# A change to a kernel

A Trainium2 kernel in raw Bass. Each change is traced through the code before it is run; then its result is given, and at the end why.

## The inputs

From the reference program:

~~~python
kernel_name = 'mk_lm_tower_d1_tok_ids1024_r4_ae53a8'
~~~

The reference program's inputs, by name, type and shape:

~~~text
x: int32 [16, 128]
mask_BS_i1_0: int32 [16, 128]
L0_tok_emb: float32 [28, 256]
L0_tok_pca_lookup: float32 [28, 20]
L0_tok_proj_w: float32 [20, 256]
L0_tok_proj_b: float32 [256]
L0_tok_fus_w: float32 [512, 256]
L0_tok_fus_b: float32 [256]
L0_tok_ln_g: float32 [256]
L0_tok_ln_b: float32 [256]
L0_attn_Wq: float32 [256, 256]
L0_attn_Wv: float32 [256, 256]
L0_attn_q_norm_w: float32 [16, 16]
L0_attn_v_norm_w: float32 [16, 16]
L0_ffn_w1: float32 [1024, 256]
L0_ffn_conv_w: float32 [1024, 1, 3]
L0_ffn_conv_b: float32 [1024]
L0_ffn_w2: float32 [256, 1024]
~~~

## The kernel

This version passes the check below. Parts that the changes do not touch are left out, as marked.

~~~python
import concourse.bass as bass
from concourse import mybir
from contextlib import ExitStack
F32 = mybir.dt.float32
F16 = mybir.dt.float16
I32 = mybir.dt.int32
I8 = mybir.dt.int8
ALU = mybir.AluOpType
ACT = mybir.ActivationFunctionType
AX = mybir.AxisListType
B, T, D = 16, 128, 256
V, PCA = 28, 20
NH, DH = 16, 16
HID = 1024
U = 2
NP = B // U
KC = D // 128
NJ = HID // 128
C = T // 2
NG = 4
EPS = 1e-5
RMS_EPS = 1e-8
# ... lines 23 to 25 left out
def lm_tower_kernel(nc, ids, mask, embT, pcaT, projwT, projb, fusw, fusb, ln_g, ln_b,
                    wqT, wvT, qw, vw, w1T, convw, convb, w2T, out):
    ctx = ExitStack()
    with ctx:
        def sb(name, shape, dt=F32):
            return ctx.enter_context(nc.sbuf_tensor(name, shape, dt))
        def pb(name):
            return ctx.enter_context(nc.psum_tensor(name, [128, 512], F32))
        def sem(name):
            return ctx.enter_context(nc.semaphore(name))
# ... lines 36 to 42 stand in the diff
        feat = sb("feat", [64, B * T])
        embT_s = sb("embT_s", [128, KC, V])
# ... lines 45 to 51 stand in the diff
        table = sb("table", [64, 2 * D])
# ... lines 53 to 55 left out
        vw_b = sb("vw_b", [128, D])
        qw_s = sb("qw_s", [128, KC])
        wq_s = sb("wq_s", [128, KC, D])
        wv_s = sb("wv_s", [128, KC, D])
        w1_s = sb("w1_s", [128, KC * HID])
        w2_s = sb("w2_s", [128, NJ * D])
# ... lines 62 to 67 left out
        cw_s = sb("cw_s", [128, NJ, 3])
        cw_x = sb("cw_x", [128, NJ, 3])
        cb_s = sb("cb_s", [128, NJ])
        ident = sb("ident", [128, 128])
        ident16 = sb("ident16", [128, 128], F16)
# ... lines 73 to 75 left out
        heads = sb("heads", [128, 8])
        parity = sb("parity", [128, 2])
# ... lines 78 to 84 stand in the diff
        ssf = sb("ssf", [128, U])
        var0 = sb("var0", [128, U])
        rstd0 = sb("rstd0", [128, U])
        bst = sb("bst", [128, U, 6])
        mv1 = sb("mv1", [128, U, 2])
        var1 = sb("var1", [128, U])
        rstd1 = sb("rstd1", [128, U])
        shift1 = sb("shift1", [128, U])
        X = sb("X", [128, U, D])
        XT = sb("XT", [128, KC, U, T])
        KM = sb("KM", [128, KC * U * 2, 2, C])
        QT = sb("QT", [128, KC, U, T])
# ... lines 97 to 113 stand in the diff
        var2 = sb("var2", [128, U])
# ... lines 115 to 123 left out
        xsT = sb("xsT", [128, 2 * U * KC * 128], F16)
# ... lines 125 to 138 left out
        PA = [pb("PA0"), pb("PA1")]
        PS = [pb("PS0"), pb("PS1")]
        PO = pb("PO")
        HB = [pb("PH0"), pb("PH1")]
        PY = pb("PY")
        def hidps(j):
            return HB[j % 2][:, 0:U * T]
        def stream(g, u):
            return h[:, bass.ds(g * (U * D) + u * D, D)]
# ... lines 148 to 150 left out
        ld_ids, ld_tab, ld_tab2, ld_att, ld_w1, ld_w2, ld_small = (sem(n) for n in (
# ... lines 152 to 178 stand in the diff
            "h_ps", "tap1_ok", "tap0_ok", "conv_ok", "silu_ok"))
        mx_c, mx_ok, mt_ps = sem("mx_c"), sem("mx_ok"), sem("mt_ps")
        b_c = sem("b_c")
        rb_ps, rb_ok, hs_ok, hq_ok, y_ps, y_ok, out_done = (sem(n) for n in (
            "rb_ps", "rb_ok", "hs_ok", "hq_ok", "y_ps", "y_ok", "out_done"))
        def wait(eng, s, value):
            if not (isinstance(value, int) and value <= 0):
                eng.wait_ge(s, value)
        def pipeline(eng, step):
            def pair(n):
# ... lines 189 to 195 left out
        def first(g):
            return 0 if isinstance(g, int) and g == 0 else None
        def on(stage, g, *part):
            if g is not None:
                stage(g, *part)
# ... lines 201 to 231 stand in the diff
                wait(sp, s_ps, 4 * g)
                sp.sem_inc(sp_seen, 1)
                wait(sp, qt_ok, g + 1)
                sp.sem_inc(sp_seen, 1)
                if isinstance(g, int) and g == 0:
                    wait(sp, vd_zero, 2)
# ... lines 238 to 250 left out
            def store(g):
                wait(sp, y_ok, g + 1)
                sp.dma_start(out[bass.ds(g * U, U), :, :].rearrange("b t d -> t b d"),
# ... lines 254 to 259 stand in the diff
            pipeline(sp, step)
            sp.wait_ge(out_done, 16 * NP)
        @block.gpsimd
        def _(pool):
            nc.gpsimd.iota(rowi[:, :], pattern=[[0, 1]], base=0, channel_multiplier=1).then_inc(pool_c, 1)
            nc.gpsimd.memset(tri128[:, :], 1.0).then_inc(pool_c, 1)
            nc.gpsimd.memset(ident[:, :], 1.0).then_inc(pool_c, 1)
            nc.gpsimd.memset(heads[:, :], 1.0).then_inc(pool_c, 1)
# ... lines 268 to 281 stand in the diff
            nc.gpsimd.memset(VD[:, :, :, :], 0.0).then_inc(vd_zero, 1)
# ... lines 283 to 312 stand in the diff
                    wait(pool, rb_ok, g + 1)
# ... lines 314 to 318 left out
            def add_tap(g, c):
                wait(pool, conv_ok, 8 * g + 2 * c + 2)
                part = hid[:, 2 * c:2 * c + 2, :, 1:T]
                nc.gpsimd.tensor_tensor(part, part, tap[:, c % 2, :, :, 0:T - 1], ALU.add).then_inc(tap0_ok, 1)
            def step(a, b, c, d):
# ... lines 324 to 327 left out
                on(quantise, d, 2)
# ... lines 329 to 357 stand in the diff
            def normalise(g):
                wait(act, shift1_ok, g + 1)
                wait(act, state_ps, g)
                for u in range(U):
                    ins = nc.scalar.activation(X[:, u, :], stream(g, u), ACT.Identity,
# ... lines 363 to 368 stand in the diff
                    ins = nc.scalar.activation(KM[:, :, r, :], PA[0][:, :].rearrange("p (n m) -> p n m", m=C),
                                               ACT.Copy, scale=parity[:, r:r + 1])
# ... lines 371 to 377 stand in the diff
                if isinstance(g, int) and g == 0:
                    wait(act, ld_att, 64)
                wait(act, qt_ps, g + 1)
                wait(act, qp_ok, 64 * g)
# ... lines 382 to 399 stand in the diff
                nc.scalar.activation(xs[:, 0, u, :], xq8[:, u, :], ACT.Copy, scale=adeq[:, u:u + 1]
                                     ).then_inc(xs_hi, 1)
# ... lines 402 to 408 stand in the diff
                wait(act, h_ps, 8 * g + j + 1)
                wait(act, hs_ok, 4 * g + j // 2 - 3)
                nc.scalar.activation(hid[:, j, :, :].rearrange("p u t -> p (u t)"), hidps(j), ACT.Identity,
                                     bias=cb_s[:, j:j + 1], scale=cw_x[:, j, 1:2])
# ... lines 413 to 467 left out
                on(take_xs, b)
# ... lines 469 to 484 stand in the diff
                             start=True, stop=True).then_inc(tab_ps, 1)
# ... lines 486 to 494 stand in the diff
            def transpose_x(g):
                wait(pe, x_ok, g + 1)
                for k in range(KC):
                    for u in range(U):
# ... lines 499 to 529 stand in the diff
                bank = PS[k]
# ... lines 531 to 537 stand in the diff
                        bank[:, b * 256:(b + 1) * 256],
                        KM[:, (k * U + u) * 2 + b, :, :].rearrange("p r m -> p (r m)"),
                        QP[:, k * U + u, :, b * C:(b + 1) * C],
                        start=True, stop=True)
# ... lines 542 to 548 stand in the diff
                        v = Vn[0:C, u, :].rearrange("p (r g e) -> p g r e", r=2, g=2 * NG)
                        ins = nc.tensor.matmul(PO[:, at:at + 128], X[0:C, u, k * 128:(k + 1) * 128],
                                               v[:, NG * k:NG * k + NG, :, :], start=True, stop=True)
                ins.then_inc(state_ps, 1)
            def attend(g, u, k):
                wait(pe, st_ok, 4 * g + 2 * u + k + 1)
# ... lines 555 to 558 left out
                for b in range(2):
# ... lines 560 to 562 left out
                    for r in range(NG):
                        hp = NG * k + r
                        v = VD[:, u, b, :].rearrange("p (r n) -> p r n", r=2)[:, :, hp * DH:(hp + 1) * DH]
                        ins = nc.tensor.matmul(
                            PO[b * C:(b + 1) * C, to + 32 * r:to + 32 * r + 32],
                            ST[k][:, (b * NG + r) * C:(b * NG + r + 1) * C], v,
                            start=(b == 0), stop=(b == 0 or r == NG - 1), skip_group_check=True)
# ... lines 570 to 579 stand in the diff
                            ins = nc.tensor.transpose(dst[:, h, u, k, :], xs[:, h, u, k * 128:(k + 1) * 128],
                                                      ident16[:, :])
                ins.then_inc(xst_ps, 1)
            def hidden(g, j):
# ... lines 584 to 588 left out
                for n, (h, k) in enumerate((h, k) for k in range(KC) for h in range(2)):
                    ins = nc.tensor.matmul(hidps(j), w1q[:, k, j * 128:(j + 1) * 128], xsT_v[:, h, :, k, :],
# ... lines 591 to 617 left out
            def step(a, b, c, d):
# ... lines 619 to 632 left out
                on(hidden, c, 3)
# ... lines 634 to 641 stand in the diff
                on(hidden, c, 7)
                on(weight_sums, first(a))
                on(turn_max, c)
                on(transpose_xs, b)
# ... lines 646 to 719 stand in the diff
                                        wmean[:, 0:1], 1.0 / XS, ALU.mult, ALU.mult).then_inc(w_ok, 1)
            def embed(g):
                wait(dve, rstd0_ok, g + 1)
                for u in range(U):
                    nc.vector.scalar_tensor_tensor(out=stream(g, u), in0=PA[u][:, D:2 * D], scalar=rstd0[:, u:u + 1],
                                                   in1=lnb_b[:, :], op0=ALU.mult, op1=ALU.add).then_inc(h1_ok, 1)
            def moments1(g):
                wait(dve, h1_ok, 2 * g + 2)
# ... lines 728 to 734 stand in the diff
                    nc.vector.bn_aggr(mv1[:, u, :], bst[:, u, :]).then_inc(mv1_ok, 1)
            def shift(g):
                wait(dve, rstd1_ok, g + 1)
                wait(dve, x_ok, g)
                nc.vector.scalar_tensor_tensor(out=shift1[:, :], in0=mv1[:, :, 0], scalar=-1.0, in1=rstd1[:, :],
# ... lines 740 to 774 stand in the diff
                nc.vector.tensor_tensor(BD[:, :, :], PO[:, :].rearrange("p (n c) -> p n c", c=128),
                                        bdmask[:, None, :].to_broadcast([128, U * KC, 128]), ALU.mult
                                        ).then_inc(bd_ok, 1)
            def mask_scores(g, u, k):
                wait(dve, s_ps, 4 * g + 2 * u + k + 1)
                wait(dve, av_ps, 4 * g + 2 * u + k - 1)
# ... lines 781 to 797 stand in the diff
                    nc.vector.bn_aggr(mv2[:, u, :], bst2[:, u, :]).then_inc(mv2_ok, 1)
            def normalise2(g):
                wait(dve, rstd2_ok, g + 1)
                for u in range(U):
                    nc.vector.tensor_scalar(xn[:, u, :], stream(g, u), mv2[:, u, 0:1],
                                            rstd2[:, u:u + 1], ALU.subtract, ALU.mult).then_inc(xn_ok, 1)
# ... lines 804 to 863 left out
            def step(a, b, c, d):
# ... lines 865 to 872 left out
# ... lines 873 to 882 stand in the diff
# ... lines 883 to 886 left out
# ... lines 887 to 901 stand in the diff
_INS = ["ids", "mask", "embT", "pcaT", "projwT", "projb", "fusw", "fusb", "ln_g", "ln_b",
        "wqT", "wvT", "qw", "vw", "w1T", "convw", "convb", "w2T"]
# ... lines 904 to 935 left out
~~~

## The check

Each version is built for the chip and then run in the instruction-level simulator with its race detector on. The run must end, and the outputs must be finite and agree with the reference within bounds. A version can fail by a data race, a semaphore race, a deadlock, NaN or inf, wrong values, a read of memory that it has not written, or a refusal by the build. The simulator fills memory that was never written with NaN and refuses most reads of bytes that still belong to an earlier tile. The race detector takes semaphore waits and drains, with what follows from them, as order. Queue order serves between TensorE's matmuls and transposes, except in the row-tile case below; on another engine it does not order a compute instruction's write after an earlier compute instruction's read, whatever the distance. It also counts as data races, when nothing orders them, two engines on one PSUM bank and 32-partition quadrant, reads included; two matmuls from different row tiles of one tiling mode into one bank and quadrant; and two Pool instructions in which different Q7 cores both read or both write the same 16 partitions, the cores being counted from each operand's start partition. A wait on an engine's compute instruction covers its earlier compute instructions. Most reads of SBUF or PSUM bytes last written under another tensor's name are refused, padding included.

## Change 1, to the kernel above

~~~diff
--- before.py
+++ after.py
@@ -36,7 +36,6 @@
         ids_b = sb("ids_b", [128, 512], I32)
         mask_b = sb("mask_b", [128, 512], I32)
         onehot = sb("onehot", [128, 512])
-        maskf = sb("maskf", [128, 512])
         hits = sb("hits", [128, 512])
         wsum = sb("wsum", [128, 512])
         wlen = sb("wlen", [128, 512])
@@ -45,7 +44,6 @@
         pcaT_s = sb("pcaT_s", [PCA, V])
         projwT_s = sb("projwT_s", [128, KC, PCA])
         projb_s = sb("projb_s", [128, KC])
-        projb_w = sb("projb_w", [128, KC, V])
         fusw_s = sb("fusw_s", [128, 2 * KC, D])
         fusb_s = sb("fusb_s", [1, D])
         pf_s = sb("pf_s", [PCA, D])
@@ -78,7 +76,7 @@
         bdmask = sb("bdmask", [128, 128])
         rowi = sb("rowi", [128, 1], I32)
         rowv = sb("rowv", [128, 1])
-        neghalf = sb("neghalf", [128, U])
+        neghalf = sb("neghalf", [128, 32])
         epsf = sb("epsf", [128, U])
         feat_p = sb("feat_p", [64, U * T])
         sq_junk = sb("sq_junk", [128, D])
@@ -97,17 +95,19 @@
         QP = sb("QP", [128, KC * U, NG, T])
         Qsq = sb("Qsq", [128, KC, U, T])
         Vsq = sb("Vsq", [128, U * D])
-        ss = sb("ss", [128, 64])
-        ssv = sb("ssv", [128, 64])
-        sneg = sb("sneg", [128, 64])
-        rsq = sb("rsq", [128, 64])
-        rr = sb("rr", [128, 64])
+        ssv = sb("ssv", [128, 32])
+        ssve = sb("ssve", [128, 32])
+        sneg = sb("sneg", [128, 32])
+        rsq = sb("rsq", [128, 32])
+        rrv = sb("rrv", [128, 32])
+        ssq = sb("ssq", [128, 32])
+        rrq = sb("rrq", [128, 32])
+        rrw = sb("rrw", [128, U, NH, DH])
         Vn = sb("Vn", [128, U, D])
         VD = sb("VD", [128, U, 2, D])
         BD = sb("BD", [128, U * KC, 128])
         ST = [sb(f"ST{k}", [128, 512]) for k in range(KC)]
         o1 = sb("o1", [128, U * D])
-        o2 = sb("o2", [128, U * D])
         h = sb("h", [128, B * D])
         bst2 = sb("bst2", [128, U, 6])
         mv2 = sb("mv2", [128, U, 2])
@@ -152,27 +152,29 @@
             "ld_ids", "ld_tab", "ld_tab2", "ld_att", "ld_w1", "ld_w2", "ld_small"))
         pool_c = sem("pool_c")
         dve_c = sem("dve_c")
+        row_c = sem("row_c")
         rows_ok = sem("rows_ok")
         feat_ok = sem("feat_ok")
         pf_ps, pf_ok, tab_ps, tab_ok = sem("pf_ps"), sem("pf_ok"), sem("tab_ps"), sem("tab_ok")
-        projb_ok = sem("projb_ok")
+        ld_pf, ident16_ok = sem("ld_pf"), sem("ident16_ok")
         wabs_ok, wsum_ps, w_ok = sem("wabs_ok"), sem("wsum_ps"), sem("w_ok")
-        vd_zero = sem("vd_zero")
+        vd_zero, mask_ok = sem("vd_zero"), sem("mask_ok")
         featp_ok = sem("featp_ok")
-        fused_ps, ssf_ok, rstd0_v, rstd0_ok = sem("fused_ps"), sem("ssf_ok"), sem("rstd0_v"), sem("rstd0_ok")
-        h1_ok, bn1_ok, mv1_ok, rstd1_v, rstd1_ok = (sem(n) for n in (
-            "h1_ok", "bn1_ok", "mv1_ok", "rstd1_v", "rstd1_ok"))
+        fused_ps, ssf_ok, rstd0_ok = sem("fused_ps"), sem("ssf_ok"), sem("rstd0_ok")
+        h1_ok, bn1_ok, mv1_ok, rstd1_ok = (sem(n) for n in (
+            "h1_ok", "bn1_ok", "mv1_ok", "rstd1_ok"))
         shift1_ok, rnd_ok = sem("shift1_ok"), sem("rnd_ok")
         bn1_seen, bn2_seen, sp_seen = sem("bn1_seen"), sem("bn2_seen"), sem("sp_seen")
+        var0_ok, var1_ok, var2_ok = sem("var0_ok"), sem("var1_ok"), sem("var2_ok")
         x_ok, xt_ps, xt_ok, km_ok = sem("x_ok"), sem("xt_ps"), sem("xt_ok"), sem("km_ok")
         qt_ps, v_ps, qt_ok, qsq_ok, vsq_ok = sem("qt_ps"), sem("v_ps"), sem("qt_ok"), sem("qsq_ok"), sem("vsq_ok")
-        ssq_ps, ss_ok = sem("ssq_ps"), sem("ss_ok")
-        rr_c = sem("rr_c")
+        ssq_ps, ssv_ok, ssq_ok, rrq_ok, rrw_ok = (sem(n) for n in ("ssq_ps", "ssv_ok", "ssq_ok", "rrq_ok", "rrw_ok"))
+        rrv_c = sem("rrv_c")
         qp_ok, vn_ok, vd_ok = sem("qp_ok"), sem("vn_ok"), sem("vd_ok")
         state_ps, bd_ok, s_ps, st_ok, av_ps = sem("state_ps"), sem("bd_ok"), sem("s_ps"), sem("st_ok"), sem("av_ps")
-        o1_ok, o2_ok, h2_ok = sem("o1_ok"), sem("o2_ok"), sem("h2_ok")
-        bn2_ok, mv2_ok, rstd2_v, rstd2_ok, xn_ok = (sem(n) for n in (
-            "bn2_ok", "mv2_ok", "rstd2_v", "rstd2_ok", "xn_ok"))
+        o1_ok, h2_ok = sem("o1_ok"), sem("h2_ok")
+        bn2_ok, mv2_ok, rstd2_ok, xn_ok = (sem(n) for n in (
+            "bn2_ok", "mv2_ok", "rstd2_ok", "xn_ok"))
         a_c = sem("a_c")
         xq_ok, xs_hi, xs_ok, xst_ps, xst_ok = (sem(n) for n in ("xq_ok", "xs_hi", "xs_ok", "xst_ps", "xst_ok"))
         h_ps, tap1_ok, tap0_ok, conv_ok, silu_ok = (sem(n) for n in (
@@ -201,31 +203,38 @@
         block = ctx.enter_context(nc.Block())
         @block.sync
         def _(sp):
-            for q in range(4):
-                sp.dma_start(ids_b[32 * q:32 * q + 32, :],
-                             ids[4 * q:4 * q + 4, :].rearrange("b t -> (b t)").partition_broadcast(32)
-                             ).then_inc(ld_ids, 16)
-                sp.dma_start(mask_b[32 * q:32 * q + 32, :],
-                             mask[4 * q:4 * q + 4, :].rearrange("b t -> (b t)").partition_broadcast(32)
-                             ).then_inc(ld_ids, 16)
+            for dst, src in ((ids_b, ids), (mask_b, mask)):
+                for q in range(4):
+                    sp.dma_start(dst[32 * q:32 * q + 32, :],
+                                 src[4 * q:4 * q + 4, :].rearrange("b t -> (b t)").partition_broadcast(32)
+                                 ).then_inc(ld_ids, 16)
+            sp.dma_start(wv_s[:, :, :], wvT.rearrange("(k p) n -> p k n", p=128)).then_inc(ld_att, 16)
             sp.dma_start(wq_s[:, :, :], wqT.rearrange("(k p) n -> p k n", p=128)).then_inc(ld_att, 16)
-            sp.dma_start(wv_s[:, :, :], wvT.rearrange("(k p) n -> p k n", p=128)).then_inc(ld_att, 16)
             sp.dma_start(qw_s[:, :], qw).then_inc(ld_att, 16)
             sp.dma_start(vw_b[:, :], vw.partition_broadcast(128)).then_inc(ld_att, 16)
-            sp.wait_ge(rows_ok, 1)
-            for q in range(4):
-                sp.dma_start(feat[0:32, 512 * q:512 * q + 512], onehot[32 * q:32 * q + 32, :]).then_inc(feat_ok, 16)
-                sp.dma_start(feat[32:64, 512 * q:512 * q + 512], wsum[32 * q:32 * q + 32, :]).then_inc(feat_ok, 16)
-            sp.dma_start(w1_s[:, :].rearrange("p (k n) -> p k n", k=KC),
-                         w1T.rearrange("(k p) n -> p k n", p=128)).then_inc(ld_w1, 16)
-            sp.dma_start(w2_s[:, :].rearrange("p (j n) -> p j n", j=NJ),
-                         w2T.rearrange("(j p) n -> p j n", p=128)).then_inc(ld_w2, 16)
-            sp.dma_start(cw_s[:, :, :], convw).then_inc(ld_small, 16)
-            sp.dma_start(cb_s[:, :], convb).then_inc(ld_small, 16)
+            def gather_features(_):
+                sp.wait_ge(rows_ok, 2)
+                for q in range(4):
+                    sp.dma_start(feat[0:32, 512 * q:512 * q + 512], onehot[32 * q:32 * q + 32, :]
+                                 ).then_inc(feat_ok, 16)
+                    sp.dma_start(feat[32:64, 512 * q:512 * q + 512], wsum[32 * q:32 * q + 32, :]
+                                 ).then_inc(feat_ok, 16)
+            def load_ffn(_):
+                sp.dma_start(w1_s[:, :].rearrange("p (k n) -> p k n", k=KC),
+                             w1T.rearrange("(k p) n -> p k n", p=128)).then_inc(ld_w1, 16)
+                sp.dma_start(w2_s[:, :].rearrange("p (j n) -> p j n", j=NJ),
+                             w2T.rearrange("(j p) n -> p j n", p=128)).then_inc(ld_w2, 16)
+                sp.dma_start(cw_s[:, :, :], convw).then_inc(ld_small, 16)
+                sp.dma_start(cb_s[:, :], convb).then_inc(ld_small, 16)
             def features(g):
+                if isinstance(g, int) and g == 0:
+                    wait(sp, rows_ok, 1)
+                    sp.dma_start(feat_p[0:32, :], onehot[0:32, 0:U * T]).then_inc(featp_ok, 16)
+                    sp.dma_start(feat_p[32:64, :], wsum[0:32, 0:U * T]).then_inc(featp_ok, 16)
+                    return
                 wait(sp, fused_ps, 2 * g)
                 sp.sem_inc(sp_seen, 1)
-                if isinstance(g, int) and g == 0:
+                if isinstance(g, int) and g == 1:
                     wait(sp, feat_ok, 128)
                 sp.dma_start(feat_p[:, :], feat[:, bass.ds(g * (U * T), U * T)]).then_inc(featp_ok, 16)
             def spread_q(g):
@@ -254,6 +263,8 @@
                              y[:, :, :]).then_inc(out_done, 16)
             def step(a, b, c, d):
                 on(features, a)
+                on(load_ffn, first(a))
+                on(gather_features, first(a))
                 on(spread_q, a)
                 on(store, d)
                 on(spread_v, a)
@@ -268,14 +279,15 @@
             nc.gpsimd.memset(ones[:, :], 1.0).then_inc(pool_c, 1)
             nc.gpsimd.memset(neghalf[:, :], -0.5).then_inc(pool_c, 1)
             nc.gpsimd.memset(epsf[:, :], EPS).then_inc(pool_c, 1)
-            pool.wait_ge(pool_c, 7)
+            nc.gpsimd.memset(table[:, :], 0.0).then_inc(pool_c, 1)
+            pool.wait_ge(pool_c, 8)
             nc.gpsimd.affine_select(out=ident[:, :], in_=ident[:, :], compare_op=ALU.is_equal, fill=0.0,
                                     base=0, pattern=[[-1, 128]], channel_multiplier=1).then_inc(pool_c, 1)
             nc.gpsimd.affine_select(out=tri128[:, :], in_=tri128[:, :], compare_op=ALU.is_ge, fill=0.0,
                                     base=0, pattern=[[1, 128]], channel_multiplier=-1).then_inc(pool_c, 1)
             nc.gpsimd.affine_select(out=heads[:, :], in_=heads[:, :], compare_op=ALU.is_ge, fill=0.0,
                                     base=0, pattern=[[-16, 8]], channel_multiplier=1).then_inc(pool_c, 1)
-            pool.wait_ge(pool_c, 10)
+            pool.wait_ge(pool_c, 11)
             nc.gpsimd.affine_select(out=heads[:, :], in_=heads[:, :], compare_op=ALU.is_ge, fill=0.0,
                                     base=15, pattern=[[16, 8]], channel_multiplier=-1).then_inc(pool_c, 1)
             nc.gpsimd.memset(QP[:, :, :, :], 0.0).then_inc(vd_zero, 1)
@@ -283,30 +295,37 @@
             def inv_root0(g):
                 wait(pool, ssf_ok, 2 * g + 2)
                 wait(pool, h1_ok, 2 * g)
-                nc.gpsimd.tensor_tensor(var0[:, :], ssf[:, :], epsf[:, :], ALU.add).then_inc(rstd0_v, 1)
-                wait(pool, rstd0_v, g + 1)
+                nc.gpsimd.tensor_tensor(var0[:, :], ssf[:, :], epsf[:, :], ALU.add).then_inc(var0_ok, 1)
+                wait(pool, var0_ok, g + 1)
                 nc.gpsimd.tensor_tensor(rstd0[:, :], var0[:, :], neghalf[:, 0:U], ALU.pow).then_inc(rstd0_ok, 1)
             def inv_root1(g):
                 wait(pool, mv1_ok, 2 * g + 2)
                 wait(pool, x_ok, g)
-                nc.gpsimd.tensor_tensor(var1[:, :], mv1[:, :, 1], epsf[:, :], ALU.add).then_inc(rstd1_v, 1)
-                wait(pool, rstd1_v, g + 1)
+                nc.gpsimd.tensor_tensor(var1[:, :], mv1[:, :, 1], epsf[:, :], ALU.add).then_inc(var1_ok, 1)
+                wait(pool, var1_ok, g + 1)
                 nc.gpsimd.tensor_tensor(rstd1[:, :], var1[:, :], neghalf[:, 0:U], ALU.pow).then_inc(rstd1_ok, 1)
-            def residual(g):
+            def inv_roots_q(g):
                 if isinstance(g, int) and g == 0:
                     wait(pool, ld_att, 64)
-                wait(pool, o1_ok, g + 1)
-                nc.gpsimd.tensor_tensor(o2[:, :].rearrange("p (u d) -> p u d", u=U),
-                                        o1[:, :].rearrange("p (u d) -> p u d", u=U),
-                                        vw_b[:, None, :].to_broadcast([128, U, D]), ALU.mult).then_inc(o2_ok, 1)
-                wait(pool, o2_ok, g + 1)
-                pair = h[:, bass.ds(g * (U * D), U * D)]
-                nc.gpsimd.tensor_tensor(pair, pair, o2[:, :], ALU.add).then_inc(h2_ok, 1)
+                wait(pool, ssq_ok, g + 1)
+                nc.gpsimd.tensor_tensor(rrq[:, :], ssq[:, :], neghalf[:, :], ALU.pow).then_inc(rrq_ok, 1)
+            def weigh_roots(g):
+                wait(pool, rrq_ok, g + 1)
+                wait(pool, o1_ok, 2 * g)
+                nc.gpsimd.tensor_tensor(rrw[:, :, :, :],
+                                        rrq[:, :].rearrange("p (u h) -> p u h", u=U)[:, :, :, None]
+                                        .to_broadcast([128, U, NH, DH]),
+                                        vw_b[:, :].rearrange("p (h e) -> p h e", h=NH)[:, None, :, :]
+                                        .to_broadcast([128, U, NH, DH]), ALU.mult).then_inc(rrw_ok, 1)
+            def residual(g, u):
+                wait(pool, o1_ok, 2 * g + u + 1)
+                nc.gpsimd.tensor_tensor(stream(g, u), stream(g, u), o1[:, u * D:(u + 1) * D], ALU.add
+                                        ).then_inc(h2_ok, 1)
             def inv_root2(g):
                 wait(pool, mv2_ok, 2 * g + 2)
                 wait(pool, xn_ok, 2 * g)
-                nc.gpsimd.tensor_tensor(var2[:, :], mv2[:, :, 1], epsf[:, :], ALU.add).then_inc(rstd2_v, 1)
-                wait(pool, rstd2_v, g + 1)
+                nc.gpsimd.tensor_tensor(var2[:, :], mv2[:, :, 1], epsf[:, :], ALU.add).then_inc(var2_ok, 1)
+                wait(pool, var2_ok, g + 1)
                 nc.gpsimd.tensor_tensor(rstd2[:, :], var2[:, :], neghalf[:, 0:U], ALU.pow).then_inc(rstd2_ok, 1)
             def quantise(g, c):
                 if c == 0:
@@ -329,29 +348,33 @@
                 on(add_tap, c, 1)
                 on(inv_root1, a)
                 on(quantise, d, 3)
-                on(residual, b)
+                on(inv_roots_q, a)
+                on(weigh_roots, a)
+                on(residual, b, 0)
+                on(residual, b, 1)
                 on(add_tap, c, 2)
                 on(inv_root2, b)
                 on(add_tap, c, 3)
             pipeline(pool, step)
         @block.scalar
         def _(act):
+            for dst, src in ((fusw_s[:, :, :], fusw.rearrange("(k p) n -> p k n", p=128)),
+                             (projwT_s[:, :, :], projwT.rearrange("(k p) f -> p k f", p=128))):
+                act.dma_start(dst, src).then_inc(ld_pf, 16)
             for dst, src in ((embT_s[:, :, :], embT.rearrange("(k p) v -> p k v", p=128)),
-                             (fusw_s[:, :, :], fusw.rearrange("(k p) n -> p k n", p=128)),
-                             (projwT_s[:, :, :], projwT.rearrange("(k p) f -> p k f", p=128)),
                              (projb_s[:, :], projb),
                              (fusb_s[:, :], fusb),
                              (pcaT_s[:, :], pcaT)):
                 act.dma_start(dst, src).then_inc(ld_tab, 16)
             act.dma_start(lng_b[:, :], ln_g.partition_broadcast(64)).then_inc(ld_tab2, 16)
             act.dma_start(lnb_b[:, :], ln_b.partition_broadcast(128)).then_inc(ld_tab2, 16)
+            act.wait_ge(pool_c, 9)
+            nc.scalar.activation(ident16[:, :], ident[:, :], ACT.Copy).then_inc(ident16_ok, 1)
             act.wait_ge(pf_ps, 1)
             nc.scalar.activation(pf_s[:, :], PA[0][0:PCA, 0:D], ACT.Copy).then_inc(pf_ok, 1)
-            act.wait_ge(pool_c, 8)
-            nc.scalar.activation(ident16[:, :], ident[:, :], ACT.Copy).then_inc(pf_ok, 1)
             def squares0(g, u):
                 wait(act, fused_ps, 2 * g + u + 1)
-                wait(act, rstd0_v, g)
+                wait(act, rstd0_ok, g)
                 wait(act, ssf_ok, 2 * g + u)
                 nc.scalar.activation(sq_junk[:, :], PA[u][:, 0:D], ACT.Square, scale=D ** -0.5,
                                      accum_out=ssf[:, u:u + 1]).then_inc(ssf_ok, 1)
@@ -363,6 +386,8 @@
                                                bias=shift1[:, u:u + 1], scale=rstd1[:, u:u + 1])
                 ins.then_inc(x_ok, 1)
             def split_parity(g):
+                if isinstance(g, int) and g == 0:
+                    wait(act, mask_ok, 1)
                 wait(act, xt_ps, g + 1)
                 wait(act, s_ps, 4 * g)
                 for r in range(2):
@@ -371,7 +396,7 @@
                 ins.then_inc(km_ok, 1)
             def take_xt(g):
                 wait(act, xt_ps, g + 1)
-                wait(act, v_ps, g)
+                wait(act, qt_ps, g)
                 nc.scalar.activation(XT[:, :, :, :].rearrange("p k u t -> p (k u t)"), PA[0][:, :],
                                      ACT.Copy).then_inc(xt_ok, 1)
             def take_q(g):
@@ -382,18 +407,18 @@
                 wait(act, av_ps, 4 * g)
                 for k in range(KC):
                     ins = nc.scalar.activation(QT[:, k, :, :].rearrange("p u t -> p (u t)"),
-                                               PA[1][:, k * U * T:(k + 1) * U * T], ACT.Copy,
+                                               PA[0][:, k * U * T:(k + 1) * U * T], ACT.Copy,
                                                scale=qw_s[:, k:k + 1])
                 ins.then_inc(qt_ok, 1)
             def square_q(g):
                 wait(act, qt_ps, g + 1)
                 wait(act, ssq_ps, g)
-                nc.scalar.activation(Qsq[:, :, :, :].rearrange("p k u t -> p (k u t)"), PA[1][:, :],
+                nc.scalar.activation(Qsq[:, :, :, :].rearrange("p k u t -> p (k u t)"), PA[0][:, :],
                                      ACT.Square, scale=DH ** -0.5).then_inc(qsq_ok, 1)
             def square_v(g):
                 wait(act, v_ps, g + 1)
-                wait(act, ss_ok, 2 * g)
-                nc.scalar.activation(Vsq[:, :], PA[0][:, :], ACT.Square, scale=DH ** -0.5).then_inc(vsq_ok, 1)
+                wait(act, ssv_ok, g)
+                nc.scalar.activation(Vsq[:, :], PA[1][:, :], ACT.Square, scale=DH ** -0.5).then_inc(vsq_ok, 1)
             def xs_high(g, u):
                 wait(act, xq_ok, 2 * g + u + 1)
                 wait(act, xst_ps, g)
@@ -402,7 +427,7 @@
             def take_xs(g):
                 wait(act, xst_ps, g + 1)
                 wait(act, h_ps, 8 * g)
-                nc.scalar.activation(xsT[:, :], PS[0][:, :].bitcast(F16), ACT.Copy).then_inc(xst_ok, 1)
+                nc.scalar.activation(xsT[:, :], HB[1][:, :].bitcast(F16), ACT.Copy).then_inc(xst_ok, 1)
             def taps(g, j):
                 if isinstance(g, int) and g == 0 and j == 0:
                     wait(act, w_ok, 3)
@@ -469,16 +494,16 @@
             pipeline(act, step)
         @block.tensor
         def _(pe):
-            pe.wait_ge(ld_tab, 96)
+            pe.wait_ge(ld_pf, 32)
             for k in range(KC):
                 ins = nc.tensor.matmul(PA[0][0:PCA, 0:D], projwT_s[:, k, :], fusw_s[:, KC + k, :],
                                        start=(k == 0), stop=(k == KC - 1))
             ins.then_inc(pf_ps, 1)
-            pe.wait_ge(projb_ok, 1)
+            pe.wait_ge(ld_tab, 64)
             for k in range(KC):
                 nc.tensor.matmul(PA[1][0:V, 0:D], embT_s[:, k, :], fusw_s[:, k, :], start=(k == 0), stop=False)
-                nc.tensor.matmul(PA[1][0:V, 0:D], projb_w[:, k, :], fusw_s[:, KC + k, :], start=False, stop=False)
-            pe.wait_ge(pool_c, 7)
+                nc.tensor.matmul(PA[1][0:V, 0:D], projb_s[:, k:k + 1].to_broadcast([128, V]), fusw_s[:, KC + k, :], start=False, stop=False)
+            pe.wait_ge(pool_c, 8)
             nc.tensor.matmul(PA[1][0:V, 0:D], ones[0:1, 0:V], fusb_s[:, :], start=False, stop=True)
             pe.wait_ge(pf_ok, 1)
             nc.tensor.matmul(PA[1][32:32 + V, 0:D], pcaT_s[:, :], pf_s[:, :],
@@ -486,9 +511,9 @@
             def fuse(g):
                 if isinstance(g, int) and g == 0:
                     wait(pe, tab_ok, 1)
-                wait(pe, featp_ok, 16 * (g + 1))
+                wait(pe, featp_ok, 16 * g + 32)
                 wait(pe, vn_ok, g)
-                wait(pe, ss_ok, 2 * g)
+                wait(pe, ssq_ok, g)
                 for u in range(U):
                     nc.tensor.matmul(PA[u][:, :], feat_p[:, u * T:(u + 1) * T], table[:, :],
                                      start=True, stop=True).then_inc(fused_ps, 1)
@@ -499,31 +524,32 @@
                         at = (k * U + u) * T
                         ins = nc.tensor.transpose(PA[0][:, at:at + T], X[:, u, k * 128:(k + 1) * 128], ident[:, :])
                 ins.then_inc(xt_ps, 1)
-            def project_q(g):
+            def project_v(g):
                 if isinstance(g, int) and g == 0:
                     wait(pe, ld_att, 64)
                 wait(pe, xt_ok, g + 1)
                 wait(pe, h1_ok, 2 * g + 2)
+                for u in range(U):
+                    for k in range(KC):
+                        ins = nc.tensor.matmul(PA[1][:, u * D:(u + 1) * D], XT[:, k, u, :], wv_s[:, k, :],
+                                               start=(k == 0), stop=(k == KC - 1))
+                ins.then_inc(v_ps, 1)
+            def project_q(g):
+                wait(pe, km_ok, g + 1)
                 for m in range(KC):
                     for k in range(KC):
-                        ins = nc.tensor.matmul(PA[1][:, m * U * T:(m + 1) * U * T],
+                        ins = nc.tensor.matmul(PA[0][:, m * U * T:(m + 1) * U * T],
                                                wq_s[:, k, m * 128:(m + 1) * 128],
                                                XT[:, k, :, :].rearrange("p u t -> p (u t)"),
                                                start=(k == 0), stop=(k == KC - 1))
                 ins.then_inc(qt_ps, 1)
-            def project_v(g):
-                wait(pe, km_ok, g + 1)
-                for u in range(U):
-                    for k in range(KC):
-                        ins = nc.tensor.matmul(PA[0][:, u * D:(u + 1) * D], XT[:, k, u, :], wv_s[:, k, :],
-                                               start=(k == 0), stop=(k == KC - 1))
-                ins.then_inc(v_ps, 1)
             def sum_q(g):
+                wait(pe, qt_ok, g + 1)
                 wait(pe, qsq_ok, g + 1)
                 for u in range(U):
                     for k in range(KC):
                         at = u * NH + k * 8
-                        ins = nc.tensor.matmul(PA[1][:, at:at + 8], Qsq[:, k, u, :], heads[:, :],
+                        ins = nc.tensor.matmul(PA[0][:, at:at + 8], Qsq[:, k, u, :], heads[:, :],
                                                start=True, stop=True)
                 ins.then_inc(ssq_ps, 1)
             def scores(g, u, k):
@@ -531,7 +557,6 @@
                 if u == 0 and k == 0:
                     wait(pe, km_ok, g + 1)
                     wait(pe, qp_ok, 64 * (g + 1))
-                    wait(pe, xst_ok, g)
                 wait(pe, st_ok, 4 * g + 2 * u + k - 1)
                 for b in range(2):
                     ins = nc.tensor.matmul(
@@ -542,7 +567,7 @@
                 ins.then_inc(s_ps, 1)
             def state(g):
                 wait(pe, vn_ok, g + 1)
-                wait(pe, o1_ok, g)
+                wait(pe, o1_ok, 2 * g)
                 for u in range(U):
                     for k in range(KC):
                         at = (u * KC + k) * 128
@@ -570,10 +595,10 @@
                 ins.then_inc(av_ps, 1)
             def transpose_xs(g):
                 wait(pe, xs_ok, 2 * g + 2)
-                wait(pe, st_ok, 4 * g + 4)
+                wait(pe, conv_ok, 8 * g)
                 if isinstance(g, int) and g == 0:
-                    wait(pe, pf_ok, 2)
-                dst = PS[0][:, :].bitcast(F16).rearrange("p (h u k t) -> p h u k t", h=2, u=U, k=KC)
+                    wait(pe, ident16_ok, 1)
+                dst = HB[1][:, :].bitcast(F16).rearrange("p (h u k t) -> p h u k t", h=2, u=U, k=KC)
                 for h in range(2):
                     for u in range(U):
                         for k in range(KC):
@@ -634,8 +659,8 @@
                 on(transpose_x, a)
                 on(hidden, c, 4)
                 on(down, d)
+                on(project_v, a)
                 on(project_q, a)
-                on(project_v, a)
                 on(hidden, c, 5)
                 on(hidden, c, 6)
                 on(sum_q, a)
@@ -646,74 +671,77 @@
             pipeline(pe, step)
         @block.vector
         def _(dve):
-            dve.wait_ge(pool_c, 7)
+            dve.wait_ge(pool_c, 8)
             for q in range(4):
                 ins = nc.vector.tensor_scalar(rowv[32 * q:32 * q + 32, :], rowi[32 * q:32 * q + 32, :],
                                               float(-32 * q), None, ALU.add)
-            ins.then_inc(dve_c, 1)
+            ins.then_inc(row_c, 1)
+            def rows(half):
+                at = slice(half * 256, half * 256 + 256)
+                def seqs(t):
+                    return t[:, at].rearrange("p (b t) -> p b t", b=2)
+                base = 1 + 9 * half
+                dve.wait_ge(row_c, base)
+                nc.vector.scalar_tensor_tensor(out=hits[:, at], in0=ids_b[:, at], scalar=rowv[:, 0:1],
+                                               in1=mask_b[:, at], op0=ALU.is_equal, op1=ALU.mult).then_inc(row_c, 1)
+                nc.vector.tensor_copy(wlen[:, at], mask_b[:, at]).then_inc(row_c, 1)
+                dve.wait_ge(row_c, base + 1)
+                nc.vector.tensor_copy(wsum[:, at], hits[:, at]).then_inc(row_c, 1)
+                for n, (src, dst) in enumerate(((mask_b, wlen), (hits, wsum))):
+                    dve.wait_ge(row_c, base + 2 + n)
+                    nc.vector.tensor_tensor(seqs(dst)[:, :, 1:T], seqs(dst)[:, :, 1:T], seqs(src)[:, :, 0:T - 1],
+                                            ALU.add).then_inc(row_c, 1)
+                for n, (src, dst) in enumerate(((mask_b, wlen), (hits, wsum))):
+                    dve.wait_ge(row_c, base + 4 + n)
+                    nc.vector.tensor_tensor(seqs(dst)[:, :, 0:T - 1], seqs(dst)[:, :, 0:T - 1], seqs(src)[:, :, 1:T],
+                                            ALU.add).then_inc(row_c, 1)
+                dve.wait_ge(row_c, base + 6)
+                nc.vector.tensor_scalar(wlen[:, at], wlen[:, at], 1.0, None, ALU.max).then_inc(row_c, 1)
+                nc.vector.tensor_scalar(onehot[:, at], ids_b[:, at], rowv[:, 0:1], None, ALU.is_equal)
+                dve.wait_ge(row_c, base + 8)
+                nc.vector.reciprocal(hits[:, at], wlen[:, at]).then_inc(row_c, 1)
+                dve.wait_ge(row_c, base + 9)
+                nc.vector.tensor_tensor(wsum[:, at], wsum[:, at], hits[:, at], ALU.mult).then_inc(rows_ok, 1)
             dve.wait_ge(ld_ids, 128)
-            nc.vector.tensor_copy(maskf[:, :], mask_b[:, :]).then_inc(dve_c, 1)
-            dve.wait_ge(dve_c, 2)
-            nc.vector.tensor_scalar(onehot[:, :], ids_b[:, :], rowv[:, 0:1], None, ALU.is_equal).then_inc(dve_c, 1)
-            nc.vector.scalar_tensor_tensor(out=hits[:, :], in0=ids_b[:, :], scalar=rowv[:, 0:1], in1=maskf[:, :],
-                                           op0=ALU.is_equal, op1=ALU.mult).then_inc(dve_c, 1)
-            def seqs(t):
-                return t[:, :].rearrange("p (b t) -> p b t", b=4)
-            for n, (src, dst) in enumerate(((maskf, wlen), (hits, wsum))):
-                dve.wait_ge(dve_c, 4 + 3 * n)
-                nc.vector.tensor_copy(dst[:, :], src[:, :]).then_inc(dve_c, 1)
-                dve.wait_ge(dve_c, 5 + 3 * n)
-                nc.vector.tensor_tensor(seqs(dst)[:, :, 1:T], seqs(dst)[:, :, 1:T], seqs(src)[:, :, 0:T - 1],
-                                        ALU.add).then_inc(dve_c, 1)
-                dve.wait_ge(dve_c, 6 + 3 * n)
-                nc.vector.tensor_tensor(seqs(dst)[:, :, 0:T - 1], seqs(dst)[:, :, 0:T - 1], seqs(src)[:, :, 1:T],
-                                        ALU.add).then_inc(dve_c, 1)
-            dve.wait_ge(dve_c, 10)
-            nc.vector.tensor_scalar(wlen[:, :], wlen[:, :], 1.0, None, ALU.max).then_inc(dve_c, 1)
-            dve.wait_ge(dve_c, 11)
-            nc.vector.reciprocal(hits[:, :], wlen[:, :]).then_inc(dve_c, 1)
-            dve.wait_ge(dve_c, 12)
-            nc.vector.tensor_tensor(wsum[:, :], wsum[:, :], hits[:, :], ALU.mult).then_inc(rows_ok, 1)
-            dve.wait_ge(ld_tab, 96)
-            nc.vector.tensor_copy(projb_w[:, :, :], projb_s[:, :, None].to_broadcast([128, KC, V])
-                                  ).then_inc(projb_ok, 1)
-            dve.wait_ge(pool_c, 11)
+            rows(0)
+            dve.wait_ge(pool_c, 12)
             nc.vector.tensor_copy(tri[0:C, :], tri128[0:C, 0:C])
             nc.vector.tensor_copy(tri[C:T, :], tri128[C:T, C:T])
             nc.vector.tensor_copy(bdmask[:, :].rearrange("p (h e) -> p h e", h=8),
                                   heads[:, :, None].to_broadcast([128, 8, DH]))
             nc.vector.tensor_reduce(parity[:, :], heads[:, :].rearrange("p (g r) -> p r g", r=2),
-                                    AX.X, ALU.add).then_inc(dve_c, 1)
-            nc.vector.memset(table[:, :], 0.0).then_inc(dve_c, 1)
+                                    AX.X, ALU.add).then_inc(mask_ok, 1)
             dve.wait_ge(tab_ps, 1)
-            dve.wait_ge(dve_c, 14)
+            dve.wait_ge(pool_c, 8)
             nc.vector.tensor_copy(table[0:V, 0:D], PA[1][0:V, 0:D])
             nc.vector.tensor_copy(table[32:32 + V, 0:D], PA[1][32:32 + V, 0:D]).then_inc(dve_c, 1)
-            dve.wait_ge(dve_c, 15)
+            dve.wait_ge(dve_c, 1)
             nc.vector.tensor_reduce(tsum[:, 0:1], table[:, 0:D], AX.X, ALU.add).then_inc(dve_c, 1)
-            dve.wait_ge(dve_c, 16)
+            dve.wait_ge(dve_c, 2)
             nc.vector.tensor_scalar(tsum[:, 1:2], tsum[:, 0:1], -1.0 / D, None, ALU.mult).then_inc(dve_c, 1)
-            dve.wait_ge(dve_c, 17)
+            dve.wait_ge(dve_c, 3)
             nc.vector.tensor_scalar(table[:, 0:D], table[:, 0:D], tsum[:, 1:2], None, ALU.add).then_inc(dve_c, 1)
-            dve.wait_ge(dve_c, 18)
+            dve.wait_ge(dve_c, 4)
             dve.wait_ge(ld_tab2, 32)
             nc.vector.tensor_tensor(table[:, D:2 * D], table[:, 0:D], lng_b[:, :], ALU.mult).then_inc(tab_ok, 1)
+            def rows_rest(_):
+                rows(1)
             def ternary_weights(_):
                 dve.wait_ge(wsum_ps, 1)
                 nc.vector.tensor_scalar(wmean[:, :], PY[:, 0:2], 1.0 / (D * HID), 1e-5, ALU.mult, ALU.max
                                         ).then_inc(dve_c, 1)
-                dve.wait_ge(dve_c, 19)
+                dve.wait_ge(dve_c, 5)
                 nc.vector.reciprocal(winv[:, :], wmean[:, :]).then_inc(dve_c, 1)
-                dve.wait_ge(dve_c, 20)
+                dve.wait_ge(dve_c, 6)
                 dve.wait_ge(ld_small, 32)
                 w1q_f = w1q[:, :, :].rearrange("p k n -> p (k n)")
                 w2q_f = w2q[:, :, :].rearrange("p j n -> p (j n)")
                 nc.vector.tensor_scalar(w8[:, :], w1_s[:, :], winv[:, 0:1], None, ALU.mult).then_inc(dve_c, 1)
-                dve.wait_ge(dve_c, 21)
+                dve.wait_ge(dve_c, 7)
                 nc.vector.tensor_scalar(w1q_f, w8[:, :], 1.0, -1.0, ALU.min, ALU.max).then_inc(w_ok, 1)
                 dve.wait_ge(w_ok, 1)
                 nc.vector.tensor_scalar(w8[:, :], w2_s[:, :], winv[:, 1:2], None, ALU.mult).then_inc(dve_c, 1)
-                dve.wait_ge(dve_c, 22)
+                dve.wait_ge(dve_c, 8)
                 nc.vector.tensor_scalar(w2q_f, w8[:, :], 1.0, -1.0, ALU.min, ALU.max).then_inc(w_ok, 1)
                 nc.vector.tensor_scalar(cw_x[:, :, :].rearrange("p j n -> p (j n)"),
                                         cw_s[:, :, :].rearrange("p j n -> p (j n)"),
@@ -728,7 +756,7 @@
                 dve.sem_inc(bn1_seen, 1)
                 for u in range(U):
                     nc.vector.bn_stats(bst[:, u, :], stream(g, u)).then_inc(bn1_ok, 1)
-                wait(dve, rstd1_v, g)
+                wait(dve, rstd1_ok, g)
                 for u in range(U):
                     wait(dve, bn1_ok, 2 * g + u + 1)
                     dve.sem_inc(bn1_seen, 1)
@@ -740,35 +768,36 @@
                                                op0=ALU.mult, op1=ALU.mult).then_inc(shift1_ok, 1)
             def sum_v(g):
                 wait(dve, vsq_ok, g + 1)
-                nc.vector.tensor_reduce(ss[:, 32:64], Vsq[:, :].rearrange("p (n e) -> p n e", e=DH),
-                                        AX.X, ALU.add).then_inc(ss_ok, 1)
+                nc.vector.tensor_reduce(ssv[:, :], Vsq[:, :].rearrange("p (n e) -> p n e", e=DH),
+                                        AX.X, ALU.add).then_inc(ssv_ok, 1)
             def take_sums(g):
                 wait(dve, ssq_ps, g + 1)
-                nc.vector.tensor_copy(ss[:, 0:32], PA[1][:, 0:32]).then_inc(ss_ok, 1)
-            def inv_roots_qv(g, n):
+                wait(dve, rrq_ok, g)
+                nc.vector.tensor_scalar(ssq[:, :], PA[0][:, 0:32], RMS_EPS, None, ALU.add).then_inc(ssq_ok, 1)
+            def inv_roots_v(g, n):
                 if n == 0:
-                    wait(dve, ss_ok, 2 * g + 2)
-                    wait(dve, o1_ok, g)
-                    nc.vector.tensor_scalar(ssv[:, :], ss[:, :], RMS_EPS, None, ALU.add).then_inc(rr_c, 1)
-                    nc.vector.tensor_scalar(sneg[:, :], ss[:, :], -0.5, -0.5 * RMS_EPS, ALU.mult, ALU.add
-                                            ).then_inc(rr_c, 1)
-                    wait(dve, rr_c, 12 * g + 1)
-                    nc.vector.tensor_scalar(rr[:, :].bitcast(I32), ssv[:, :].bitcast(I32), -0.5, float(0x5F3759DF),
-                                            ALU.mult, ALU.add).then_inc(rr_c, 1)
+                    wait(dve, ssv_ok, g + 1)
+                    nc.vector.tensor_scalar(ssve[:, :], ssv[:, :], RMS_EPS, None, ALU.add).then_inc(rrv_c, 1)
+                    nc.vector.tensor_scalar(sneg[:, :], ssv[:, :], -0.5, -0.5 * RMS_EPS, ALU.mult, ALU.add
+                                            ).then_inc(rrv_c, 1)
+                    wait(dve, rrv_c, 12 * g + 1)
+                    nc.vector.tensor_scalar(rrv[:, :].bitcast(I32), ssve[:, :].bitcast(I32), -0.5, float(0x5F3759DF),
+                                            ALU.mult, ALU.add).then_inc(rrv_c, 1)
                 else:
-                    wait(dve, rr_c, 12 * g + 3 * n)
-                    nc.vector.tensor_tensor(rsq[:, :], rr[:, :], rr[:, :], ALU.mult).then_inc(rr_c, 1)
-                    wait(dve, rr_c, 12 * g + 3 * n + 1)
-                    nc.vector.tensor_tensor(rsq[:, :], rsq[:, :], sneg[:, :], ALU.mult).then_inc(rr_c, 1)
-                    wait(dve, rr_c, 12 * g + 3 * n + 2)
-                    nc.vector.scalar_tensor_tensor(out=rr[:, :], in0=rsq[:, :], scalar=1.5, in1=rr[:, :],
-                                                   op0=ALU.add, op1=ALU.mult).then_inc(rr_c, 1)
+                    wait(dve, rrv_c, 12 * g + 3 * n)
+                    nc.vector.tensor_tensor(rsq[:, :], rrv[:, :], rrv[:, :], ALU.mult).then_inc(rrv_c, 1)
+                    wait(dve, rrv_c, 12 * g + 3 * n + 1)
+                    nc.vector.tensor_tensor(rsq[:, :], rsq[:, :], sneg[:, :], ALU.mult).then_inc(rrv_c, 1)
+                    wait(dve, rrv_c, 12 * g + 3 * n + 2)
+                    nc.vector.scalar_tensor_tensor(out=rrv[:, :], in0=rsq[:, :], scalar=1.5, in1=rrv[:, :],
+                                                   op0=ALU.add, op1=ALU.mult).then_inc(rrv_c, 1)
             def scale_v(g):
-                wait(dve, rr_c, 12 * g + 12)
+                wait(dve, rrv_c, 12 * g + 12)
                 wait(dve, vd_ok, 64 * g)
+                wait(dve, state_ps, g)
                 nc.vector.tensor_tensor(Vn[:, :, :].rearrange("p u (n e) -> p (u n) e", e=DH),
-                                        PA[0][:, :].rearrange("p (n e) -> p n e", e=DH),
-                                        rr[:, 32:64, None].to_broadcast([128, 32, DH]), ALU.mult).then_inc(vn_ok, 1)
+                                        PA[1][:, :].rearrange("p (n e) -> p n e", e=DH),
+                                        rrv[:, :, None].to_broadcast([128, 32, DH]), ALU.mult).then_inc(vn_ok, 1)
             def mask_state(g):
                 wait(dve, state_ps, g + 1)
                 wait(dve, av_ps, 4 * g)
@@ -781,17 +810,18 @@
                 nc.vector.tensor_tensor(ST[k][:, :].rearrange("p (n l) -> p n l", l=C),
                                         PS[k][:, :].rearrange("p (n l) -> p n l", l=C),
                                         tri[:, None, :].to_broadcast([128, 2 * NG, C]), ALU.mult).then_inc(st_ok, 1)
-            def scale_out(g):
-                wait(dve, av_ps, 4 * g + 4)
-                wait(dve, o2_ok, g)
-                nc.vector.tensor_tensor(o1[:, :].rearrange("p (n e) -> p n e", e=DH),
-                                        PO[:, :].rearrange("p (n e) -> p n e", e=DH),
-                                        rr[:, 0:32, None].to_broadcast([128, 32, DH]), ALU.mult).then_inc(o1_ok, 1)
-            def moments2(g):
-                wait(dve, h2_ok, g + 1)
-                for u in range(U):
-                    nc.vector.bn_stats(bst2[:, u, :], stream(g, u)).then_inc(bn2_ok, 1)
-                wait(dve, rstd2_v, g)
+            def scale_out(g, u):
+                if u == 0:
+                    wait(dve, av_ps, 4 * g + 4)
+                    wait(dve, rrw_ok, g + 1)
+                wait(dve, h2_ok, 2 * g + u - 1)
+                nc.vector.tensor_tensor(o1[:, u * D:(u + 1) * D], PO[:, u * D:(u + 1) * D],
+                                        rrw[:, u, :, :].rearrange("p h e -> p (h e)"), ALU.mult).then_inc(o1_ok, 1)
+            def moments2(g, u):
+                wait(dve, h2_ok, 2 * g + u + 1)
+                nc.vector.bn_stats(bst2[:, u, :], stream(g, u)).then_inc(bn2_ok, 1)
+            def variances2(g):
+                wait(dve, rstd2_ok, g)
                 for u in range(U):
                     wait(dve, bn2_ok, 2 * g + u + 1)
                     dve.sem_inc(bn2_seen, 1)
@@ -873,10 +903,13 @@
                 on(embed, a)
                 on(moments1, a)
                 on(conv, c, 3)
-                on(scale_out, b)
+                on(scale_out, b, 0)
+                on(scale_out, b, 1)
                 on(shift, a)
                 on(conv, c, 4)
-                on(moments2, b)
+                on(moments2, b, 0)
+                on(moments2, b, 1)
+                on(variances2, b)
                 on(conv, c, 5)
                 on(hid_max, c, 0)
                 on(finish, d)
@@ -887,15 +920,16 @@
                 on(conv, c, 6)
                 on(sum_v, a)
                 on(take_sums, a)
-                on(inv_roots_qv, a, 0)
+                on(inv_roots_v, a, 0)
                 on(xs_low, b, 0)
-                on(inv_roots_qv, a, 1)
+                on(inv_roots_v, a, 1)
                 on(xs_low, b, 1)
-                on(inv_roots_qv, a, 2)
+                on(inv_roots_v, a, 2)
                 on(conv, c, 7)
-                on(inv_roots_qv, a, 3)
+                on(inv_roots_v, a, 3)
                 on(scale_v, a)
                 on(ternary_weights, first(a))
+                on(rows_rest, first(a))
                 on(hid_max, c, 1)
                 on(hid_scales, c)
             pipeline(dve, step)
~~~

### Trace

1. The diff, in order.
   - Buffers: `maskf`, `projb_w`, `o2`, `ss` and `rr` go. `ssve`, `rrv`, `ssq`, `rrq` and `rrw` come. `neghalf` widens to 32 columns.
   - Semaphores: `row_c`, `ld_pf`, `ident16_ok`, `mask_ok`, `var*_ok`, `ssv_ok`, `ssq_ok`, `rrq_ok`, `rrw_ok` and `rrv_c` are new.
   - SP: the first pair's features come straight from `onehot`/`wsum`; the gather and FFN loads move into step 0.
   - Pool: memset of `table`; new `inv_roots_q` and `weigh_roots`; `residual` split by u and its place in the step list set.
   - ACT: load groups, `ident16` earlier, PA0/PA1 swapped, `take_xs` from HB[1].
   - PE: broadcast `projb_s`, V before Q, banks swapped, xs transposes into HB[1].
   - DVE: `rows(half)`, renumbered `dve_c`, V-only roots, split `scale_out` and `moments2`, `rows_rest`.

2. Do the `row_c` numbers in `rows` add up? `rowv` gives 1. For half 0, base is 1: hits 2, wlen 3, wsum 4, four shifted adds 5 to 8, max 9, reciprocal 10. The waits 2, 3, 4, 5, 6, 7, 9 and 10 each name the producer of the operand read. Half 1 has base 10, the value just reached. The reciprocal overwrites `hits` after row_c 9, past its last reader at 8. The product gives `rows_ok` 1, then 2. The counts hold.

3. First features: `feat_p[0:32, :]` takes `onehot[0:32, 0:256]`, sequences 0 and 1, after `rows_ok` 1. Two DMAs make `featp_ok` 32, and `fuse` waits 16*g+32: 32, 48, ..., 144 at g=7. `rows(1)` writes columns 256 to 511, disjoint from the bytes in flight. Can `gather_features`, which waits for `rows_ok` 2, hold SP for ever? In step 0 DVE reaches `rows_rest` after `scale_v(0)` and `ternary_weights`; `load_ffn` is issued before the gather, and the printed step-0 waits on `vd_ok` and `qp_ok` by DVE and ACT are for 0. That loop does not close.

4. `pool_c`: the eight first instructions give 8 with `table` last, ident 9, tri 10, heads 11 and 12. ACT waits 9 for `ident`, DVE waits 12 for `tri128` and `heads`, and PE waits 8 for `ones`. `table` is zeroed before DVE's copies by the wait for 8. `dve_c` runs 1 to 4 for the table and 5 to 8 in `ternary_weights`, matching its waits.

5. Table matmuls: `ld_pf` reaches 32 and `ld_tab` 64 (embT, projb, fusb, pcaT). `projb_s[:, k:k+1].to_broadcast([128, V])` is a stationary operand with an element step of 0 and dim 0 stepping partitions; the Trainium skill (SBUF) takes partitions from dim 0 and makes later dims element steps, so the shape fits.

6. PA banks: `project_v` writes PA[1] after `h1_ok` 2g+2, past `embed`'s reads. `project_q` writes PA[0] after `km_ok` and, through the earlier `xt_ok` wait, past both ACT reads. `sum_q` overwrites PA[0] columns 0 to 31 after `qt_ok` and `qsq_ok`. `fuse` waits `vn_ok` g and `ssq_ok` g, the last readers of each bank. `take_xt` waits `qt_ps` g, Q now being the last reader of XT. The ACT step list is left out, so its order of `split_parity` against `take_q` is not visible.

7. HB[1]: `transpose_xs(g)` waits `conv_ok` 8*g, that is all eight convolutions of the pair before, and sits after `hidden(c, 7)`. `take_xs` is ACT's last stage in a step. The F16 view holds 2*2*2*128 = 1024 elements, all written. The banks used by `turn_max` are left out.

8. Is `rrq` overwritten while still read on Pool? `inv_roots_q(g)` waits `ssq_ok` g+1; DVE's `scale_out(g-1)`, which waited `rrw_ok` g, stands before `take_sums(g)` on DVE. The write is ordered. `Vn` is protected by the added `state_ps` g and by `vd_ok` 64*g. `rrw` is protected by `o1_ok` 2*g.

9. Do the new Pool waits agree with DVE's order? Pool's list is `on(inv_roots_q, a)`, `on(weigh_roots, a)`, `on(residual, b, 0)`, `on(residual, b, 1)`. DVE's list is `on(scale_out, b, 0)`, `on(scale_out, b, 1)`, `on(shift, a)`, `on(moments2, b, 0)`, and later `on(sum_v, a)`, `on(take_sums, a)`.
   Step 0 (a=0, b absent): `take_sums(0)` gives `ssq_ok` 1, Pool makes `rrq_ok` 1 and `rrw_ok` 1, and no residual is due. This step runs through.

10. The next step where both are present, a=1 and b=0: `scale_out(0, 0)` needs `rrw_ok` 1, held, and `h2_ok` -1, skipped; `scale_out(0, 1)` needs `h2_ok` 0, skipped. `o1_ok` reaches 2. Then `moments2(0, 0)` runs `wait(dve, h2_ok, 1)`.
   The only increments of `h2_ok` printed are in `residual`. On Pool `residual(0, 0)` stands behind `inv_roots_q(1)`, which runs `wait(pool, ssq_ok, 2)`.
   `ssq_ok` is 1; the second increment is in `take_sums(1)`, behind `moments2(0, 0)` on DVE. DVE waits for Pool at `h2_ok` 1, and Pool waits for DVE at `ssq_ok` 2.

11. Could something open that loop? A stalled wait holds its own queue, since the Trainium skill gives each engine its own instruction stream, with the VectorE and GpSimdE queues strict FIFO. `take_sums` is listed once, and `residual` once per u. The left-out start of the DVE list cannot hold the missing `take_sums`, which stands in print later on. The pairing in `pipeline` is left out, but b must be an earlier pair than a, as `scale_out` needs results of `scale_v`; any step that carries both meets the loop. Before the change `residual` waited only for `o1_ok`, so Pool reached it with no need of pair a's sums.

12. The rest: the split `bn2_ok` numbering 2g+u+1 is consistent, and `variances2` waits `rstd2_ok` g before rewriting `mv2`. No earlier race or bad read is found in step 0. The loop in step 10 depends on no timing, so the forecast is a hang in the second pipeline step, with Pool at `ssq_ok` 2 and DVE at `h2_ok` 1.

Verdict before the run: it deadlocks (chance of passing: 3 in 100).

### Result

The version deadlocked.

~~~text
DeadlockException: Deadlock detected!
simulate(): machine quiescent with 11 timeline(s) still parked — deadlock:
  Core 0: DVE waits for PL, PL waits for DVE.
  The program has branches, so an instruction said to be still to come may never run.
  Core 0: DVE is stuck at I-2155 (BNStats, kernel.py:822): h2_ok (Sem163) is 0 and must be >= 1. PL I-259 (TensorTensor, kernel.py:322) would add 1, but comes 3 instructions after I-254, where PL is stuck; 9 more instructions would add to it.
  Core 0: PL is stuck at I-254 (TensorTensor, kernel.py:311): ssq_ok (Sem150) is 1 and must be >= 2. DVE I-2183 (TensorScalarPtr, kernel.py:776) would add 1, but comes 17 instructions after I-2155, where DVE is stuck; 3 more instructions would add to it.
  Core 0: ACT is stuck at I-555 (Activation, kernel.py:425): xq_ok (Sem169) is 0 and must be >= 1. DVE I-2177 (TensorScalarPtr, kernel.py:849) would add 1, but comes 13 instructions after I-2155, where DVE is stuck; 9 more instructions would add to it.
  Core 0: PE is stuck at I-1228 (EventSemaphore, just befor
~~~

## Trying a fix

Step 10 found this loop: DVE's BNStats needs `h2_ok` 1 from Pool, while Pool's `pow` needs `ssq_ok` 2 from DVE. The root stages must also follow `inv_root2(b)`: `xq_ok`'s producer lies 13 instructions after BNStats, before `take_sums`, likely behind `rstd2_ok`. The message is cut at PE.

~~~diff
--- before.py
+++ after.py
@@ -349,6 +349,4 @@
                 on(inv_root1, a)
                 on(quantise, d, 3)
-                on(inv_roots_q, a)
-                on(weigh_roots, a)
                 on(residual, b, 0)
                 on(residual, b, 1)
@@ -356,4 +354,6 @@
                 on(inv_root2, b)
                 on(add_tap, c, 3)
+                on(inv_roots_q, a)
+                on(weigh_roots, a)
             pipeline(pool, step)
         @block.scalar
~~~

Pool now supplies the residuals, `inv_root2` and the last tap before it waits for `take_sums(a)`. `rrw` is first needed by `scale_out` in a later step, and the `ssq_ok`, `rrq_ok` and `o1_ok` waits still order its buffers. No count or space changes. The main risk is a race in later steps that the hang hid, around HB[1] or the left-out stages; a pass is still likely. Chance of passing: 84 in 100.

The patched version passed the check.

The run confirms that, with the residuals ahead of the root stages, every step ends and no race shows; the patched version was not run on a chip. It cures the loop and keeps every stage of the change, giving up only the roots' place ahead of the residuals, the last two taps and `inv_root2`. That they must follow `inv_root2` rests on left-out DVE lines and was not tested alone. A place just before `on(add_tap, c, 3)` might also do.

## Why change 1 failed

The rule that decides the case: each queue runs in its printed order, and a wait holds all that follows it. The Trainium skill gives each engine its own instruction stream, synchronised through semaphores, so a chip would hang too; this was not run there. Before the change no stage on Pool waited for pair a's query sums: DVE computed both sets of roots itself in `inv_roots_qv`, so `residual` could always be reached.

The trace in hindsight. The forecast was right, and steps 9 and 10 decided it. Step 11 rightly found no second place for `take_sums` or `residual`; that a step carries a=1 with b=0 rested on the left-out `pipeline`, and the stall confirms it. Step 3's doubt is settled too: SP's gather lets the patched version run to its end. Steps 6 and 7 named left-out lines (ACT's list, `turn_max`'s banks); the patched version keeps those lines and passes. One aside is too strong: step 11 says that before the change `residual` "waited only for `o1_ok`", but it also waited for `ld_att` 64 at the first pair and for its own `o2_ok`; neither needs pair a's sums, so the conclusion stands.

To carry over. When new stages with waits are inserted into one engine's in-order step list, follow each wait to its increment on the other engine and check that nothing ahead of that increment waits, directly or through another engine, for a stage now placed behind the new one. Do so for every kind of step, starting with the first in which more than one pair is live.
